# A change to a kernel

A Trainium2 kernel in Tile. Each change is traced through the code before it is run; then its result is given, and at the end why.

## The kernel

This version passes the check below. Parts that the changes do not touch are left out, as marked.

~~~python
from contextlib import ExitStack
import concourse.bass as bass
import concourse.tile as tile
from concourse import mybir
from concourse._compat import with_exitstack
from concourse.masks import make_identity
F32 = mybir.dt.float32
BF16 = mybir.dt.bfloat16
F16 = mybir.dt.float16
I32 = mybir.dt.int32
AF = mybir.ActivationFunctionType
OP = mybir.AluOpType
AX = mybir.AxisListType
P = 128
ALPHA = 0.2
EPS = 1e-5
TILES = 35
GT = 5
PITCH = 36
CHUNK = 15
RUN = 72
KC = 5
def bcast(ap, parts=P):
    return bass.AP(tensor=ap.tensor, offset=ap.offset, ap=[[0, parts], *[list(x) for x in ap.ap]])
@with_exitstack
def kernel_body(ctx: ExitStack, tc: tile.TileContext, x, src, dst, w_heads, b_heads, a_heads,
# ... lines 27 to 29 left out
    N, F = x.shape
    E = src.shape[0]
    H, D = b_heads.shape
    HD = H * D
    R1 = HD + H
    R2 = F + 1
    NE = w1.shape[0]
    KF = F // P
    KH = HD // P
    NB = -(-N // P)
    LAST = N - (NB - 1) * P
    EP = 125
    EC = E // EP
    assert EP * EC == E
    CAP = TILES * P
    PIT = PITCH * P
    SLOTS = NB * PIT + E + RUN
    W = CHUNK * KC
    SEGS = EC // W
    assert SEGS * W == EC and 2 * NB <= P and RUN <= (PITCH - TILES) * P
    CB = 7
    assert NB % CB == 0
    tiles = [TILES] * NB
    mean_tiles = (E - N) * LAST // N + LAST
    tiles[NB - 1] = min(TILES, -(-(mean_tiles + 256) // (P * GT)) * GT)
    RBL = 3
    NCH = -(-NB // RBL)
    ZROW = NB * P
    dram = ctx.enter_context(tc.tile_pool(name="dram", bufs=1, space=bass.MemoryType.DRAM))
    srt = dram.tile([2 * SLOTS, 1], F16, name="srt")
    srow = dram.tile([NB * PIT], BF16, name="srow")
    tab1 = dram.tile([NB * P + 1, R1], F32, name="tab1")
# ... lines 62 to 76 stand in the diff
    nc.gpsimd.iota(iota_e, pattern=[[1, NE]], base=0, channel_multiplier=0, allow_small_or_imprecise_dtypes=True)
    zero = const.tile([1, R1], F32, name="zero")
    nc.vector.memset(zero, 0.0)
    nc.sync.dma_start(tab1[ZROW:, :], zero)
    nc.sync.dma_start(tab2[ZROW:, :], zero[:, :R2])
    dst_idx = [const.tile([P, RBL * PITCH], I32, name=f"dst_idx{c}") for c in range(NCH)]
    sloc = [const.tile([P, RBL * PITCH], F32, name=f"sloc{c}") for c in range(NCH)]
    over_i = const.tile([1, 1], I32, name="over_i")
    s1 = const.tile([P, NB, H], F32, name="s1")
    s2 = const.tile([P, NB, 1], F32, name="s2")
    sel1 = const.tile([P, NB, 3, H], BF16, name="sel1")
    sel2 = const.tile([P, NB, 3, 1], BF16, name="sel2")
    def pieces(pool, to, of, k):
        left = pool.tile([P, NB, k], F32, name=f"left{k}")
        nc.vector.tensor_copy(to[:, :, 0, :], of)
        nc.vector.tensor_sub(left, of, to[:, :, 0, :])
        nc.vector.tensor_copy(to[:, :, 1, :], left)
# ... lines 94 to 99 stand in the diff
    nc.sync.dma_start(src_i, src.rearrange("(p c) -> p c", p=EP))
    dst_i = sp.tile([EP, EC], I32, name="dst_i")
    nc.scalar.dma_start(dst_i, dst.rearrange("(p c) -> p c", p=EP))
    none = sp.tile([P, NB * PITCH], F16, name="none")
    nc.gpsimd.memset(none, 0.0)
    for i in range(2):
        nc.sync.dma_start(srt[i * SLOTS:i * SLOTS + NB * PIT, :].rearrange("(p c) k -> p (c k)", p=P), none)
    block_no = sp.tile([EP, NB, W], F16, name="block_no")
    nc.gpsimd.iota(block_no, pattern=[[1, NB], [0, W]], base=0, channel_multiplier=0,
                   allow_small_or_imprecise_dtypes=True)
    place_no = sp.tile([EP, RUN, W], F16, name="place_no")
    nc.gpsimd.iota(place_no, pattern=[[1, RUN], [0, W]], base=0, channel_multiplier=0,
                   allow_small_or_imprecise_dtypes=True)
    before = sp.tile([P, P], F16, name="before")
    nc.vector.tensor_scalar(before, iota_n, iota_p, None, op0=OP.is_gt)
    eye = sp.tile([P, P], F16, name="eye")
    nc.vector.tensor_copy(eye, ident)
    ones = sp.tile([P, P], F32, name="ones")
    nc.vector.memset(ones, 1.0)
    tmp = sp.tile([EP, EC], I32, name="tmp")
    tmp2 = sp.tile([EP, EC], I32, name="tmp2")
    dig = sp.tile([EP, EC], F16, name="dig")
    nc.vector.tensor_single_scalar(tmp, src_i, 7, op=OP.logical_shift_right)
    nc.vector.tensor_copy(dig, tmp)
    kept = sp.tile([EP, 2, EC], F16, name="kept")
    nc.vector.tensor_scalar(tmp, src_i, P - 1, 3, op0=OP.bitwise_and, op1=OP.logical_shift_left)
    nc.vector.tensor_single_scalar(tmp2, dst_i, 10, op=OP.logical_shift_right)
    nc.vector.scalar_tensor_tensor(kept[:, 0, :], tmp, 8.0, tmp2, op0=OP.add, op1=OP.add)
    nc.vector.tensor_single_scalar(tmp, dst_i, 1023, op=OP.bitwise_and)
# ... lines 129 to 133 left out
    for d in range(1, CHUNK):
        same = sw.tile([EP, SEGS, CHUNK - 1, KC], F16, name="same")
        nc.vector.tensor_tensor(same[:, :, d - 1:, :], digs[:, :, d:, :], digs[:, :, :CHUNK - d, :], op=OP.is_equal)
# ... lines 137 to 139 left out
    nc.vector.tensor_single_scalar(start, iota_p, float(NB), op=OP.is_ge)
    nc.vector.tensor_scalar_mul(start, start, float(SLOTS - NB * PIT))
    nc.vector.scalar_tensor_tensor(start, iota_p, float(PIT), start, op0=OP.mult, op1=OP.add)
# ... lines 143 to 145 left out
    def batches(n, of):
        return [(i, min(i + of, n)) for i in range(0, n, of)]
    for g in range(SEGS):
        cols = slice(g * W, (g + 1) * W)
        here = sw.tile([EP, NB, W], F16, name="here", bufs=1)
        for lo, hi in batches(NB, 25):
            nc.vector.tensor_tensor(here[:, lo:hi], dig[:, None, cols].to_broadcast([EP, hi - lo, W]),
                                    block_no[:, lo:hi], op=OP.is_equal)
        up_ps = bank("ps", "up_ps")
# ... lines 155 to 161 left out
        pos = bank("pt", "pos")
        for lo, hi in batches(NB, 10):
            mine = sw.tile([EP, 10, W], F16, name="mine", bufs=3)
            nc.vector.tensor_mul(
                mine[:, :hi - lo].rearrange("p b (j k) -> p b j k", j=CHUNK),
                here[:, lo:hi].rearrange("p b (j k) -> p b j k", j=CHUNK),
                up[:EP, lo:hi, None, :].to_broadcast([EP, hi - lo, CHUNK, KC]))
            for b in range(lo, hi):
                nc.tensor.matmul(pos[:EP, :W], eye[:EP, :EP], mine[:, b - lo, :], start=(b == 0), stop=(b == NB - 1))
        place = sw.tile([EP, W], F16, name="place")
        nc.vector.tensor_add(place, pos[:EP, :W], left[:, cols])
        slot = sw.tile([EP, RUN, W], F16, name="slot")
        for r0, r1 in batches(RUN, 36):
            nc.vector.tensor_tensor(slot[:, r0:r1], place[:, None, :].to_broadcast([EP, r1 - r0, W]),
                                    place_no[:, r0:r1], op=OP.is_equal)
        what = sw.tile([EP, B2, W], F16, name="what")
        for i in range(2):
            for lo, hi in batches(NB, 25):
                nc.vector.tensor_mul(what[:, i * NB + lo:i * NB + hi], here[:, lo:hi],
                                     kept[:, i, None, cols].to_broadcast([EP, hi - lo, W]))
        c0 = g * KC
        nc.vector.tensor_tensor_scan(end[:B2, 1 + c0:1 + c0 + KC], count[:B2, c0:c0 + KC], count[:B2, c0:c0 + KC],
                                     initial=end[:B2, c0:c0 + 1], op0=OP.add, op1=OP.max)
        to = sw.tile([P, KC], I32, name="to")
        nc.vector.tensor_copy(to[:B2], end[:B2, c0:c0 + KC])
        for k in range(KC):
            run_ps = bank("acc", "run_ps")
# ... lines 189 to 191 left out
            run = sw.tile([P, RUN], F16, name="run", bufs=4)
            nc.scalar.copy(run[:B2], run_ps[:B2, :RUN])
            nc.gpsimd.indirect_dma_start(
                out=srt, out_offset=bass.IndirectOffsetOnAxis(ap=to[:B2, k:k + 1], axis=0),
                in_=run[:B2], in_offset=None)
    most = sp.tile([P, 2], F32, name="most")
    nc.vector.tensor_reduce(most[:NB, :1], count[:NB], axis=AX.X, op=OP.max)
# ... lines 199 to 201 left out
    nc.vector.tensor_single_scalar(room, iota_p, float(NB - 1), op=OP.is_ge)
    nc.vector.tensor_scalar(room, room, float((tiles[NB - 1] - TILES) * P), float(CAP), op0=OP.mult, op1=OP.add)
    nc.vector.tensor_tensor(most[:NB, 1:], most[:NB, 1:], room[:NB], op=OP.is_gt)
    over_ps = bank("pt", "over_ps")
    nc.tensor.matmul(over_ps[:, :2], ones[:NB, :], most[:NB, :], start=True, stop=True)
    over = sp.tile([P, 1], F32, name="over")
    nc.vector.tensor_reduce(over, over_ps[:, :2], axis=AX.X, op=OP.max)
# ... lines 209 to 211 left out
    nc.vector.tensor_scalar(good, over, -1.0, 1.0, op0=OP.mult, op1=OP.add)
    with ExitStack() as hs:
        hp = hs.enter_context(tc.tile_pool(name="h_c", bufs=1))
        hw = hs.enter_context(tc.tile_pool(name="h_w", bufs=2))
        C1 = HD + 2 * H
        wt = hp.tile([P, KF, C1], F32, name="wt")
        nc.scalar.dma_start(wt[:, :, :HD], w_heads.rearrange("(k p) n -> p k n", p=P))
        bias = hp.tile([P, C1], F32, name="bias")
        nc.scalar.dma_start(bias[:, :HD], bcast(b_heads.rearrange("h d -> (h d)")))
        pr = hp.tile([P, H, D], F32, name="pr")
        for i, part in enumerate((a_heads[:, D:], a_heads[:, :D])):
            av = hp.tile([P, H, D], F32, name=f"a_{i}")
            nc.scalar.dma_start(av, bcast(part))
            to = slice(HD + i * H, HD + (i + 1) * H)
            for of in [wt[:, k, :] for k in range(KF)] + [bias]:
                nc.vector.tensor_mul(pr, of[:, :HD].rearrange("p (h d) -> p h d", h=H), av)
                nc.vector.tensor_reduce(of[:, to], pr, axis=AX.X, op=OP.add)
# ... lines 229 to 231 left out
        nc.vector.tensor_copy(rest, bias[:1, :])
# ... lines 233 to 239 left out
        for c0 in range(0, NB, CB):
            xc = hw.tile([P, CB, F], F32, name="xc")
            full = min(CB, N // P - c0)
            if full < CB:
                nc.gpsimd.memset(xc[:, full, :], 0.0)
                nc.sync.dma_start(xc[:LAST, full, :], x[(NB - 1) * P:, :])
            nc.sync.dma_start(xc[:, :full, :], x[c0 * P:(c0 + full) * P, :].rearrange("(b p) f -> p b f", p=P))
            st = hw.tile([P, CB, nc.vector.BN_STATS_DIM], F32, name="st")
            mv = hw.tile([P, CB, 2], F32, name="mv")
            for i in range(CB):
                nc.vector.bn_stats(st[:, i, :], xc[:, i, :])
# ... lines 251 to 256 left out
            nc.vector.scalar_tensor_tensor(shift, mv[:, :, 0], -1.0, rstd, op0=OP.mult, op1=OP.mult)
            for i in range(CB):
                b = c0 + i
                xn = hw.tile([P, F], F32, name="xn")
                nc.scalar.activation(xn, xc[:, i, :], AF.Identity, scale=rstd[:, i:i + 1], bias=shift[:, i:i + 1])
                pt = bank("pt", "pt")
                for k in range(KF):
                    nc.tensor.transpose(pt[:, k * P:(k + 1) * P], xn[:, k * P:(k + 1) * P], ident)
                xt = hw.tile([P, KF, P], F32, name="xt")
                nc.scalar.copy(xt.rearrange("p k n -> p (k n)"), pt[:, :F])
                ph = bank("acc", "ph")
                pk = bank("ps", "pk")
                nc.tensor.matmul(ph, ones3, b3[:, :HD], start=True, stop=False)
                for k in range(KF):
                    nc.tensor.matmul(ph, xt[:, k, :], wt[:, k, :HD], start=False, stop=(k == KF - 1))
                nc.tensor.matmul(pk[:, :2 * H], ones3, b3[:, HD:], start=True, stop=False)
                for k in range(KF):
                    nc.tensor.matmul(pk[:, :2 * H], xt[:, k, :], wt[:, k, HD:], start=False, stop=(k == KF - 1))
                row = hw.tile([P, R1], F32, name="row")
                nc.scalar.copy(row[:, :HD], ph)
                nc.scalar.copy(row[:, HD:], pk[:, :H])
                nc.scalar.copy(s1[:, b, :], pk[:, H:2 * H])
                nc.sync.dma_start(tab1[b * P:(b + 1) * P, :], row)
        nc.sync.dma_start(ssrc1.rearrange("(b p) h -> p b h", p=P), s1)
        pieces(hp, sel1, s1, H)
    for c in range(NCH):
        n = min(RBL, NB - c * RBL) * PITCH
        t0 = c * RBL * PIT
        got = sw.tile([P, 2, P], F16, name="got")
        for i in range(2):
            nc.sync.dma_start(got[:n, i, :], srt[i * SLOTS + t0:i * SLOTS + t0 + n * P, :].rearrange(
                "(t p) k -> t (p k)", p=P))
        num = sw.tile([P, P], I32, name="num")
        nc.vector.tensor_scalar_mul(num[:n], got[:n, 0, :], good[:n])
        own = sw.tile([P, P], I32, name="own")
        nc.vector.tensor_single_scalar(own[:n], num[:n], 3, op=OP.logical_shift_right)
        lf = sw.tile([P, P], F32, name="lf")
        nc.vector.tensor_scalar_add(lf[:n], own[:n], -1.0)
        lb = sw.tile([P, P], BF16, name="lb")
        nc.vector.tensor_copy(lb[:n], lf[:n])
        nc.sync.dma_start(srow[t0:t0 + n * P].rearrange("(t p) -> t p", p=P), lb[:n])
        nc.vector.tensor_single_scalar(num[:n], num[:n], 7, op=OP.bitwise_and)
        df = sw.tile([P, P], F32, name="df")
        nc.vector.scalar_tensor_tensor(df[:n], num[:n], 1024.0, got[:n, 1, :], op0=OP.mult, op1=OP.add)
        void = sw.tile([P, P], F32, name="void")
        nc.vector.tensor_single_scalar(void[:n], lf[:n], 0.0, op=OP.is_lt)
        nc.vector.scalar_tensor_tensor(df[:n], void[:n], float(2 * ZROW), df[:n], op0=OP.mult, op1=OP.add)
        nc.vector.tensor_scalar_min(df[:n], df[:n], float(ZROW))
        pe = bank("pt", "pe")
        nc.tensor.transpose(pe[:, :n], df[:n, :], ident[:n, :n])
        nc.tensor.transpose(pe[:, P:P + n], lf[:n, :], ident[:n, :n])
        nc.vector.tensor_copy(dst_idx[c][:, :n], pe[:, :n])
# ... lines 309 to 386 stand in the diff
        gd = es.enter_context(tc.tile_pool(name=f"any_d{layer}", bufs=1, space=bass.MemoryType.DRAM))
        gc = es.enter_context(tc.tile_pool(name=f"any_c{layer}", bufs=1))
        gw = es.enter_context(tc.tile_pool(name=f"any_w{layer}", bufs=1))
        sums = gd.tile([rows + P, width], F32, name=f"sums{layer}")
        zeros = gc.tile([P, width], F32, name="zeros")
        nc.vector.memset(zeros, 0.0)
        for b in range(NB + 1):
            nc.sync.dma_start(sums[b * P:(b + 1) * P, :], zeros)
        lower = gc.tile([P, P], F32, name="lower")
        nc.vector.tensor_scalar(lower, iota_n, iota_p, None, op0=OP.is_lt)
        with tc.For_i(0, EC, 1) as i:
            si = gw.tile([EP, 1], I32, name="si")
            nc.sync.dma_start(si, src.rearrange("(p c) -> p c", p=EP)[:, bass.ds(i, 1)])
            di = gw.tile([EP, 1], I32, name="di")
            nc.sync.dma_start(di, dst.rearrange("(p c) -> p c", p=EP)[:, bass.ds(i, 1)])
            gt = gw.tile([EP, row], F32, name="gt_any")
            nc.gpsimd.indirect_dma_start(out=gt, out_offset=None, in_=table,
                                         in_offset=bass.IndirectOffsetOnAxis(ap=di, axis=0))
            sg = gw.tile([EP, k], F32, name="sg")
            nc.gpsimd.indirect_dma_start(out=sg, out_offset=None, in_=ssrc,
                                         in_offset=bass.IndirectOffsetOnAxis(ap=si, axis=0))
            nc.vector.tensor_add(sg, sg, gt[:, width:])
            ee = gw.tile([EP, k], F32, name="ee_any")
            edge_weights(gw, ee, sg)
            hv = gt[:, :width].rearrange("p (h d) -> p h d", h=k)
            nc.vector.tensor_mul(hv, hv, ee[:, :, None].to_broadcast([EP, k, width // k]))
            sf = gw.tile([EP, 1], F32, name="sf")
            nc.vector.tensor_copy(sf, si)
            wide = gw.tile([EP, P], F32, name="wide")
            nc.vector.tensor_copy(wide, sf.to_broadcast([EP, P]))
            pt = bank("pt", "pt_any")
            nc.tensor.transpose(pt[:, :EP], wide, ident[:EP, :EP])
            same = gw.tile([EP, EP], F32, name="same")
            nc.vector.tensor_scalar(same, pt[:EP, :EP], sf, None, op0=OP.is_equal)
# ... lines 421 to 423 left out
            nc.vector.tensor_reduce(many, prev, axis=AX.X, op=OP.max)
            to = gw.tile([EP, 1], F32, name="to")
            nc.vector.tensor_scalar(to, iota_p[:EP], float(rows), sf, op0=OP.add, op1=OP.subtract)
            nc.vector.scalar_tensor_tensor(to, to, many, sf, op0=OP.mult, op1=OP.add)
            ti = gw.tile([EP, 1], I32, name="ti")
            nc.vector.tensor_copy(ti, to)
            acc = bank("acc", "acc_any")
            nc.tensor.matmul(acc[:EP, :width], same, gt[:, :width], start=True, stop=True)
            old = gw.tile([EP, width], F32, name="old")
            nc.gpsimd.indirect_dma_start(out=old, out_offset=None, in_=sums,
                                         in_offset=bass.IndirectOffsetOnAxis(ap=ti, axis=0))
            nc.vector.tensor_add(old, old, acc[:EP, :width])
            nc.gpsimd.indirect_dma_start(out=sums, out_offset=bass.IndirectOffsetOnAxis(ap=ti, axis=0),
                                         in_=old, in_offset=None)
        return sums
    def middle(ms):
        mc = ms.enter_context(tc.tile_pool(name="mid_c", bufs=1))
        mw = ms.enter_context(tc.tile_pool(name="mid_w", bufs=2))
        C2 = F + 2
        gam = mc.tile([P, KH], F32, name="gam")
        bet = mc.tile([P, KH], F32, name="bet")
        with nc.allow_non_contiguous_dma(reason="a column of 128 features"):
            nc.scalar.dma_start(gam, g_heads.rearrange("h d -> (h d)").rearrange("(k p) -> p k", p=P))
            nc.scalar.dma_start(bet, beta_heads.rearrange("h d -> (h d)").rearrange("(k p) -> p k", p=P))
        wo = mc.tile([P, KH, C2], F32, name="wo")
        nc.scalar.dma_start(wo[:, :, :F], w_out.rearrange("(k p) n -> p k n", p=P))
        bo = mc.tile([P, C2], F32, name="bo")
        nc.scalar.dma_start(bo[:, :F], bcast(b_out))
        ao = mc.tile([P, 2, F], F32, name="ao")
        nc.scalar.dma_start(ao, bcast(a_out.rearrange("(s f) -> s f", s=2)))
        pr = mc.tile([P, F], F32, name="pr_m")
        for i in range(2):
            for of in [wo[:, k, :] for k in range(KH)] + [bo]:
                nc.vector.scalar_tensor_tensor(pr, of[:, :F], 1.0, ao[:, 1 - i, :], op0=OP.mult, op1=OP.mult,
# ... lines 458 to 464 stand in the diff
        def block_done(b, acc):
            av = acc.rearrange("p (h d) -> p h d", h=H)
            mean = mw.tile([P, H], F32, name="mean")
            nc.vector.tensor_reduce(mean, av, axis=AX.X, op=OP.add)
            nc.vector.tensor_scalar_mul(mean, mean, 1.0 / D)
            hc = mw.tile([P, H, D], F32, name="hc")
# ... lines 471 to 486 stand in the diff
                nc.scalar.activation(ht[:, k, :], pt[:, k * P:(k + 1) * P], AF.Relu, scale=gam[:, k:k + 1],
# ... lines 488 to 497 stand in the diff
            nc.vector.tensor_copy(s2[:, b, :], row[:, R2:])
        return block_done
    def tail(ts):
        BB = 4
        tp = ts.enter_context(tc.tile_pool(name="tok_c", bufs=1))
        tw = ts.enter_context(tc.tile_pool(name="tok_w", bufs=2))
        gam2 = tp.tile([P, F], F32, name="gam2")
        nc.scalar.dma_start(gam2, bcast(g_out))
        bet2 = tp.tile([P, F], F32, name="bet2")
        nc.scalar.dma_start(bet2, bcast(beta_out))
        rws = tp.tile([P, KF, NE], F32, name="rws")
        nc.scalar.dma_start(rws, router.rearrange("(k p) e -> p k e", p=P))
        w1s = tp.tile([P, NE, KF, F], F32, name="w1s")
        nc.scalar.dma_start(w1s, w1.rearrange("e (k p) n -> p e k n", p=P))
        b1s = tp.tile([P, NE, KF], F32, name="b1s")
        nc.scalar.dma_start(b1s, b1)
        b2s = tp.tile([NE, F], F32, name="b2s")
        nc.scalar.dma_start(b2s, b2)
        w2s = tp.tile([P, NE, KF, F], F32, name="w2s")
# ... lines 517 to 523 stand in the diff
                nc.vector.memset(xq[:, full, :], 0.0)
                nc.sync.dma_start(xq[:LAST, full, :], x[(NB - 1) * P:, :])
# ... lines 526 to 532 stand in the diff
            nc.vector.bn_aggr(m2, s6)
# ... lines 534 to 579 stand in the diff
                return tw.tile([P, BB, *dims], F32, name=name)[:, :nb]
            iota_b = iota_e[:, None, :].to_broadcast([P, nb, NE])
            red = scratch("red")
            nc.vector.tensor_reduce(red, logits, axis=AX.X, op=OP.max)
# ... lines 584 to 589 stand in the diff
            tops = []
            for i in range(2):
                top = scratch(f"top{i}")
                nc.vector.tensor_reduce(top, prob, axis=AX.X, op=OP.max)
                eq = scratch(f"eq{i}", NE)
                nc.vector.tensor_tensor(eq, prob, over_experts(top), op=OP.is_equal)
                nc.vector.scalar_tensor_tensor(eq, eq, -float(NE), iota_b, op0=OP.mult, op1=OP.add)
                lowest = scratch(f"lowest{i}")
                nc.vector.tensor_reduce(lowest, eq, axis=AX.X, op=OP.min)
                nc.vector.tensor_scalar_add(lowest, lowest, float(NE))
                one = scratch(f"one{i}", NE)
                nc.vector.tensor_tensor(one, iota_b, over_experts(lowest), op=OP.is_equal)
# ... lines 602 to 607 stand in the diff
            nc.vector.reciprocal(red, red)
# ... lines 609 to 674 stand in the diff
                nc.sync.dma_start(ssrc2.rearrange("(b p) h -> p b h", p=P), s2)
            sums = every_edge(es, 2, tab2, ssrc2, 1, F)
            done, more = tail(es)
            bw = es.enter_context(tc.tile_pool(name="back2", bufs=2))
# ... lines 679 to 685 stand in the diff
    import concourse.bacc as bacc
    from concourse.bass_utils import run_bass_kernel_spmd
    a = {k: np.asarray(v) for k, v in inputs.items()}
    H, D, F = a["L0_gnn_W_heads"].shape
    NE = a["L0_ffn_b1"].shape[0]
    laid = {
        "x": a["x"],
        "src": a["src"],
        "dst": a["dst"],
        "w_heads": a["L0_gnn_W_heads"].transpose(2, 0, 1).reshape(F, H * D),
        "b_heads": a["L0_gnn_b_heads"],
        "a_heads": a["L0_gnn_a_heads"],
        "g_heads": a["L0_gnn_g_heads"],
        "beta_heads": a["L0_gnn_beta_heads"],
        "w_out": a["L0_gnn_W_out"].T,
        "b_out": a["L0_gnn_b_out"],
        "a_out": a["L0_gnn_a_out"],
        "g_out": a["L0_gnn_g_out"],
        "beta_out": a["L0_gnn_beta_out"],
        "router": a["L0_ffn_router_w"].T,
        "w1": a["L0_ffn_w1"],
        "b1": a["L0_ffn_b1"].reshape(NE, F // P, P).transpose(2, 0, 1),
        "w2": a["L0_ffn_w2"],
        "b2": a["L0_ffn_b2"],
    }
    nc = bacc.Bacc("TRN2", target_bir_lowering=False, num_devices=1)
    arrays, args = {}, []
    for name, v in laid.items():
        v = np.ascontiguousarray(v)
        arrays[f"in_{name}_dram"] = v
        args.append(nc.dram_tensor(f"in_{name}_dram", v.shape, mybir.dt.from_np(v.dtype), kind="ExternalInput").ap())
    args.append(nc.dram_tensor("out_dram", a["x"].shape, F32, kind="ExternalOutput").ap())
# ... lines 718 to 721 left out
~~~

## The check

Each version is built for the chip and then run in the instruction-level simulator with its race detector on. The run must end, and the outputs must be finite and agree with the reference within bounds. A version can fail by a data race, a semaphore race, a deadlock, NaN or inf, wrong values, a read of memory that it has not written, or a refusal by the build. The simulator fills memory that was never written with NaN and refuses most reads of bytes that still belong to an earlier tile. Tile gives a tile its slot at its first write; tiles of one tag take their slots in the order in which the code first writes them, while other ready work may be reordered; a deadlock over slots is found when the kernel is built.

## Change 1, to the kernel above

~~~diff
--- before.py
+++ after.py
@@ -62,15 +62,17 @@
     ssrc1 = dram.tile([NB * P, H], F32, name="ssrc1")
     tab2 = dram.tile([NB * P + 1, R2], F32, name="tab2")
     const = ctx.enter_context(tc.tile_pool(name="const", bufs=1))
-    psum = ctx.enter_context(tc.tile_pool(name="psum", bufs=2, space=bass.MemoryType.PSUM))
+    banks = {}
+    def psum_of(stage, es, **bufs):
+        assert sum(bufs.values()) <= 8
+        banks["pool"] = es.enter_context(tc.tile_pool(name=f"psum_{stage}", bufs=1, space=bass.MemoryType.PSUM))
+        banks["bufs"] = bufs
     def bank(tag, name):
-        return psum.tile([P, 512], F32, tag=tag, name=name, bufs=1 if tag in ("ph", "iota") else 2)
+        return banks["pool"].tile([P, 512], F32, tag=tag, name=name, bufs=banks["bufs"][tag])
     ident = const.tile([P, P], F32, name="ident")
     make_identity(nc, ident)
     iota_n = const.tile([P, P], F32, name="iota_n")
     nc.gpsimd.iota(iota_n, pattern=[[1, P]], base=0, channel_multiplier=0, allow_small_or_imprecise_dtypes=True)
-    iota_ps = psum.tile([P, 512], F32, tag="iota", name="iota_ps", bufs=1)
-    nc.vector.tensor_copy(iota_ps[:, :P], iota_n)
     iota_p = const.tile([P, 1], F32, name="iota_p")
     nc.gpsimd.iota(iota_p, pattern=[[0, 1]], base=0, channel_multiplier=1, allow_small_or_imprecise_dtypes=True)
     iota_e = const.tile([P, NE], F32, name="iota_e")
@@ -94,6 +96,7 @@
         nc.vector.tensor_sub(left, left, to[:, :, 1, :])
         nc.vector.tensor_copy(to[:, :, 2, :], left)
     sort = ExitStack()
+    psum_of("sort", sort, acc=2, ps=2, pt=2, ph=1)
     sp = sort.enter_context(tc.tile_pool(name="sort", bufs=1))
     sw = sort.enter_context(tc.tile_pool(name="sort_w", bufs=2))
     src_i = sp.tile([EP, EC], I32, name="src_i")
@@ -309,78 +312,98 @@
         nc.vector.tensor_copy(sloc[c][:, :n], pe[:, P:P + n])
     sort.close()
     def edge_weights(pool, ee, sc):
-        lr = pool.tile(list(sc.shape), F32, name="lr")
+        lr = pool.tile(list(sc.shape), F32, name="lr", bufs=2)
         nc.vector.scalar_tensor_tensor(lr, sc, ALPHA, sc, op0=OP.mult, op1=OP.max)
         nc.scalar.activation(ee, lr, AF.Exp, scale=-1.0)
     def edges(es, layer, table, sel, k, width, block_done, more=None):
         row = width + k
-        eb = es.enter_context(tc.tile_pool(name=f"edge_b{layer}", bufs=6))
-        ew = es.enter_context(tc.tile_pool(name=f"edge_w{layer}", bufs=2))
-        state = {}
-        def first(b, g):
-            rb = eb.tile([P, GT * P], BF16, name="rb")
+        GB = 6 if k > 1 else 8
+        RB = 6
+        eb = es.enter_context(tc.tile_pool(name=f"edge_b{layer}", bufs=1))
+        if k > 1:
+            iota_ps = bank("iota", "iota_ps")
+            nc.vector.tensor_copy(iota_ps[:, :P], iota_n)
+        groups = [(b, g) for b in range(NB) for g in range(tiles[b] // GT)]
+        now = [{} for _ in groups]
+        accs = {}
+        def tile_of(n, name, shape, bufs, dtype=F32):
+            now[n][name] = eb.tile(shape, dtype, name=name, bufs=bufs)
+            return now[n][name]
+        def where(n):
+            b, g = groups[n]
+            return b, b // RBL, (b % RBL) * PITCH + g * GT
+        def sources(n):
+            b, g = groups[n]
             r0 = b * PIT + g * GT * P
-            nc.sync.dma_start(rb, bcast(srow[r0:r0 + GT * P]))
-            c, t0 = b // RBL, (b % RBL) * PITCH + g * GT
-            gt = ew.tile([P, GT, row], F32, name="gt", bufs=4)
+            nc.sync.dma_start(tile_of(n, "rb", [P, GT * P], RB, BF16), bcast(srow[r0:r0 + GT * P]))
+        def gather(n):
+            b, c, t0 = where(n)
+            gt = tile_of(n, "gt", [P, GT, row], GB)
             for j in range(GT):
                 nc.gpsimd.indirect_dma_start(
                     out=gt[:, j, :], out_offset=None, in_=table,
                     in_offset=bass.IndirectOffsetOnAxis(ap=dst_idx[c][:, t0 + j:t0 + j + 1], axis=0))
-            ot = ew.tile([P, GT * P], BF16, name="ot")
-            nc.vector.tensor_scalar(ot, rb, iota_p, None, op0=OP.is_equal)
-            ps = bank("ps", "ps")
+        def one_hot(n):
+            nc.vector.tensor_scalar(tile_of(n, "ot", [P, GT * P], 3, BF16), now[n]["rb"], iota_p, None, op0=OP.is_equal)
+        def source_sums(n):
+            ot = now[n]["ot"]
+            ps = now[n]["ps"] = bank("ps", "ps")
             for j in range(GT):
                 nc.tensor.matmul(ps[:, j * 3 * k:(j + 1) * 3 * k], ot[:, j * P:(j + 1) * P],
-                                 sel[:, b].rearrange("p t k -> p (t k)"), start=True, stop=True)
-            ssum = ps[:, 128:128 + GT * k].rearrange("p (j k) -> p j k", j=GT)
-            nc.vector.tensor_reduce(ssum, ps[:, :GT * 3 * k].rearrange("p (j t k) -> p j k t", j=GT, t=3), axis=AX.X,
-                                    op=OP.add)
-            sc = ew.tile([P, GT, k], F32, name="sc")
-            nc.vector.tensor_add(sc, ssum, gt[:, :, width:])
+                                 sel[:, groups[n][0]].rearrange("p t k -> p (t k)"), start=True, stop=True)
+        def weigh(n):
+            ssum = eb.tile([P, GT, k], F32, name="ssum", bufs=2)
+            nc.vector.tensor_reduce(ssum, now[n]["ps"][:, :GT * 3 * k].rearrange("p (j t k) -> p j k t", j=GT, t=3),
+                                    axis=AX.X, op=OP.add)
+            nc.vector.tensor_add(ssum, ssum, now[n]["gt"][:, :, width:])
             if k > 1:
-                ee = ps[:, 256:256 + GT * k].rearrange("p (j k) -> p j k", j=GT)
+                ee = now[n]["ee"] = bank("ee", "ee")[:, :GT * k].rearrange("p (j k) -> p j k", j=GT)
             else:
-                ee = ew.tile([P, GT, k], F32, name="ee")
-            edge_weights(ew, ee, sc)
-            hot = ew.tile([P, GT, P], F32, name="hot")
+                ee = tile_of(n, "ee", [P, GT, k], 3)
+            edge_weights(eb, ee, ssum)
+        def messages(n):
+            b, c, t0 = where(n)
+            gt, ee = now[n]["gt"], now[n]["ee"]
+            hot = tile_of(n, "hot", [P, GT, P], 3)
             sl = sloc[c][:, t0:t0 + GT]
             if k > 1:
                 nc.vector.tensor_tensor(hot, iota_ps[:, None, :P].to_broadcast([P, GT, P]),
                                         sl[:, :, None].to_broadcast([P, GT, P]), op=OP.is_equal)
-            else:
-                for j in range(GT):
-                    nc.vector.tensor_scalar(hot[:, j, :], iota_n, sl[:, j:j + 1], ee[:, j, :],
-                                            op0=OP.is_equal, op1=OP.mult)
-            return gt, ee, hot
-        def second(b, g, got):
-            gt, ee, hot = got
-            if g == 0:
-                state["acc"] = bank("acc", "acc")
-            acc = state["acc"]
-            if k > 1:
-                msg = ew.tile([P, GT, width], F32, name="msg")
+                msg = tile_of(n, "msg", [P, GT, width], 3)
                 nc.vector.tensor_mul(msg.rearrange("p j (h d) -> p j h d", h=k),
                                      gt[:, :, :width].rearrange("p j (h d) -> p j h d", h=k),
                                      ee[:, :, :, None].to_broadcast([P, GT, k, width // k]))
             else:
-                msg = gt
+                now[n]["msg"] = gt
+                for j in range(GT):
+                    nc.vector.tensor_scalar(hot[:, j, :], iota_n, sl[:, j:j + 1], ee[:, j, :],
+                                            op0=OP.is_equal, op1=OP.mult)
+        def add(n):
+            b, g = groups[n]
             last = tiles[b] // GT - 1
+            if g == 0:
+                accs[b] = bank("acc", "acc")
             for j in range(GT):
-                nc.tensor.matmul(acc[:, :width], hot[:, j, :], msg[:, j, :width], start=(g == 0 and j == 0),
-                                 stop=(g == last and j == GT - 1))
-            if g == last:
-                block_done(b, acc[:, :width])
-        pending = None
-        for b in range(NB):
-            for g in range(tiles[b] // GT):
-                got = first(b, g)
-                if pending is not None:
-                    second(*pending)
-                    if more:
-                        more()
-                pending = (b, g, got)
-        second(*pending)
+                nc.tensor.matmul(accs[b][:, :width], now[n]["hot"][:, j, :], now[n]["msg"][:, j, :width],
+                                 start=(g == 0 and j == 0), stop=(g == last and j == GT - 1))
+            now[n] = None
+            return b if g == last else None
+        stages = [(weigh, 2), (messages, 1), (source_sums, 4), (add, 0), (one_hot, 5), (sources, 5 + RB), (gather, GB)]
+        running = []
+        t = -5 - RB
+        with tc.manual_schedule():
+            while t < len(groups) or running or (more and more(len(groups))):
+                for stage, ahead in stages:
+                    if 0 <= t + ahead < len(groups):
+                        b = stage(t + ahead)
+                        if b is not None:
+                            running.append((t + 2, block_done(b, accs.pop(b)[:, :width])))
+                for of in list(running):
+                    if of[0] <= t and next(of[1], True):
+                        running.remove(of)
+                if more and t < len(groups):
+                    more()
+                t += 1
     def every_edge(es, layer, table, ssrc, k, width):
         row = width + k
         rows = NB * P
@@ -458,7 +481,7 @@
                                                accum_out=of[:, F + i:F + i + 1])
         ones_m = mc.tile([P, P], F32, name="ones_m")
         nc.vector.memset(ones_m, 1.0)
-        pw = bank("pt", "pw")
+        pw = bank("acc", "pw")
         for k in range(KH):
             nc.tensor.matmul(pw[:, :C2], ones_m, wo[:, k, :], start=(k == 0), stop=(k == KH - 1))
         nc.vector.tensor_sub(bo, bo, pw[:, :C2])
@@ -471,16 +494,20 @@
             nc.vector.tensor_sub(hc, av, mean[:, :, None].to_broadcast([P, H, D]))
             sq = mw.tile([P, H, D], F32, name="sq")
             nc.scalar.activation(sq, hc, AF.Square)
+            yield
             rs = mw.tile([P, H], F32, name="rs")
             nc.vector.tensor_reduce(rs, sq, axis=AX.X, op=OP.add)
             nc.vector.tensor_scalar(rs, rs, 1.0 / D, EPS, op0=OP.mult, op1=OP.add)
             nc.scalar.activation(rs, rs, AF.Sqrt)
+            yield
             nc.vector.reciprocal(rs, rs)
             nc.vector.tensor_mul(hc, hc, rs[:, :, None].to_broadcast([P, H, D]))
             hf = hc.rearrange("p h d -> p (h d)")
-            pt = bank("pt", "pt2")
+            pt = bank("mid", "pt2")
             for k in range(KH):
                 nc.tensor.transpose(pt[:, k * P:(k + 1) * P], hf[:, k * P:(k + 1) * P], ident)
+            yield
+            yield
             ht = mw.tile([P, KH, P], F32, name="ht")
             ex = mw.tile([P, KH, P], F32, name="ex")
             for k in range(KH):
@@ -488,10 +515,13 @@
                                      bias=bet[:, k:k + 1])
                 nc.scalar.activation(ex[:, k, :], pt[:, k * P:(k + 1) * P], AF.Exp, scale=gam[:, k:k + 1],
                                      bias=bet[:, k:k + 1])
+            yield
             nc.vector.scalar_tensor_tensor(ht, ex, 1.0, ht, op0=OP.min, op1=OP.add)
-            ph = bank("ph", "ph2")
+            ph = bank("mid", "ph2")
             for k in range(KH):
                 nc.tensor.matmul(ph[:, :C2], ht[:, k, :], wo[:, k, :], start=(k == 0), stop=(k == KH - 1))
+            yield
+            yield
             row = mw.tile([P, C2], F32, name="row2")
             nc.vector.tensor_add(row, ph[:, :C2], bo)
             nc.sync.dma_start(tab2[b * P:(b + 1) * P, :], row[:, :R2])
@@ -517,7 +547,7 @@
         for e in range(NE):
             nc.scalar.dma_start(w2s[:, e], w2[e].rearrange("(k p) n -> p k n", p=P))
         def load_x(c0):
-            xq = tw.tile([P, BB, F], F32, name="xq", bufs=3)
+            xq = tw.tile([P, BB, F], F32, name="xq", bufs=4)
             nb = min(BB, NB - c0)
             full = min(nb, N // P - c0)
             if full < nb:
@@ -526,7 +556,7 @@
             if full:
                 nc.sync.dma_start(xq[:, :full, :], x[c0 * P:(c0 + full) * P, :].rearrange("(b p) f -> p b f", p=P))
             return xq
-        def normed(to, of):
+        def scale_of(of):
             s6 = tw.tile([P, nc.vector.BN_STATS_DIM], F32, name="s6")
             m2 = tw.tile([P, 2], F32, name="m2")
             nc.vector.bn_stats(s6, of)
@@ -534,46 +564,62 @@
             r = tw.tile([P, 1], F32, name="r")
             nc.vector.tensor_scalar_add(r, m2[:, 1:], EPS)
             nc.scalar.activation(r, r, AF.Sqrt)
+            return m2, r
+        def normed(to, of, m2, r):
             nc.vector.reciprocal(r, r)
             nc.vector.tensor_scalar(to, of, m2[:, 0:1], r, op0=OP.subtract, op1=OP.mult)
-        state = {"next": load_x(0)}
+        state = {"next": load_x(0), "credit": 0.0}
         todo = []
         def block_done(b, acc):
             i = b % BB
             c0 = b - i
             nb = min(BB, NB - c0)
             if i == 0:
+                while len(todo) > 1:
+                    more(1)
                 state["x"] = state["next"]
                 if c0 + BB < NB:
                     state["next"] = load_x(c0 + BB)
-                state["tokt"] = tw.tile([P, KF, BB * P], F32, name="tokt")
-                state["logits"] = tw.tile([P, BB, NE], F32, name="logits")
+                state["tokt"] = tw.tile([P, KF, BB * P], F32, name="tokt", bufs=3)
+                state["logits"] = tw.tile([P, BB, NE], F32, name="logits", bufs=3)
             xq, tokt, logits = state["x"], state["tokt"], state["logits"]
+            xc = xq[:, i, :]
+            m2, r = scale_of(acc)
+            yield
             hb = tw.tile([P, F], F32, name="hb")
-            normed(hb, acc)
+            normed(hb, acc, m2, r)
             nc.vector.tensor_mul(hb, hb, gam2)
             nc.vector.tensor_add(hb, hb, bet2)
             ex = tw.tile([P, F], F32, name="ex2")
             nc.scalar.activation(ex, hb, AF.Exp)
+            yield
             nc.vector.tensor_scalar(ex, ex, 1.0, -1.0, op0=OP.min, op1=OP.add)
             nc.vector.scalar_tensor_tensor(ex, hb, 0.0, ex, op0=OP.max, op1=OP.add)
-            xc = xq[:, i, :]
             nc.vector.tensor_add(xc, xc, ex)
+            m2, r = scale_of(xc)
+            yield
             tok = tw.tile([P, F], F32, name="tok")
-            normed(tok, xc)
+            normed(tok, xc, m2, r)
             nc.vector.tensor_add(xc, xc, tok)
             pt = bank("pt", "pt3")
             for k in range(KF):
                 nc.tensor.transpose(pt[:, k * P:(k + 1) * P], tok[:, k * P:(k + 1) * P], ident)
+            yield
+            yield
             nc.scalar.copy(tokt[:, :, i * P:(i + 1) * P], pt[:, :F].rearrange("p (k n) -> p k n", k=KF))
+            yield
             pl = bank("pt", "pl")
             for k in range(KF):
                 nc.tensor.matmul(pl[:, :NE], tokt[:, k, i * P:(i + 1) * P], rws[:, k, :],
                                  start=(k == 0), stop=(k == KF - 1))
+            yield
+            yield
             nc.vector.tensor_copy(logits[:, i, :], pl[:, :NE])
             if i == nb - 1:
-                todo.append(experts(c0, nb, xq, tokt, routes(logits[:, :nb, :], nb)))
-        def routes(logits, nb):
+                comb = tw.tile([P, BB, NE], F32, name="comb")
+                yield from routes(logits[:, :nb, :], nb, comb[:, :nb])
+                todo.append(experts(c0, nb, xq, tokt, comb))
+        def routes(logits, nb, comb):
             def over_experts(v):
                 return v[:, :, None].to_broadcast([P, nb, NE])
             def scratch(name, *dims):
@@ -584,6 +630,7 @@
             nc.vector.tensor_sub(logits, logits, over_experts(red))
             prob = scratch("prob", NE)
             nc.scalar.activation(prob, logits, AF.Exp)
+            yield
             nc.vector.tensor_reduce(red, prob, axis=AX.X, op=OP.add)
             nc.vector.reciprocal(red, red)
             nc.vector.tensor_mul(prob, prob, over_experts(red))
@@ -602,6 +649,7 @@
                 if i == 0:
                     nc.vector.scalar_tensor_tensor(prob, one, -2.0, prob, op0=OP.mult, op1=OP.add)
                 tops.append((top, one))
+                yield
             (t0, o0), (t1, o1) = tops
             nc.vector.tensor_add(red, t0, t1)
             nc.vector.tensor_scalar_max(red, red, 1e-12)
@@ -609,66 +657,101 @@
             for t, o in tops:
                 nc.vector.tensor_mul(t, t, red)
                 nc.vector.tensor_mul(o, o, over_experts(t))
-            comb = tw.tile([P, BB, NE], F32, name="comb")
-            nc.vector.tensor_add(comb[:, :nb], o0, o1)
-            return comb
+            nc.vector.tensor_add(comb, o0, o1)
         def experts(c0, nb, xq, tokt, comb):
             W = nb * P
-            for i in range(nb):
-                pc = bank("ph", "pc")
-                nc.tensor.transpose(pc[:NE, :P], comb[:, i, :], ident)
-                ct = tw.tile([NE, P], F32, name="ct")
-                nc.vector.tensor_copy(ct, pc[:NE, :P])
-                pb2 = bank("iota", "pb2")
-                nc.tensor.matmul(pb2[:, :F], ct, b2s, start=True, stop=True)
-                nc.vector.tensor_add(xq[:, i, :], xq[:, i, :], pb2[:, :F])
-            yield True
-            for e in range(NE):
-                h1 = tw.tile([P, KF, BB * P], F32, name="h1")
-                for f in range(KF):
-                    ph = bank("pt", "ph3")
+            pairs = [(i, min(i + 2, nb)) for i in range(0, nb, 2)]
+            ct = tw.tile([NE, BB * P], F32, name="ct")
+            def combine():
+                pc = bank("ffn", "pc")
+                for i in range(nb):
+                    nc.tensor.transpose(pc[:NE, i * P:(i + 1) * P], comb[:, i, :], ident)
+                return lambda: nc.vector.tensor_copy(ct[:, :W], pc[:NE, :W])
+            def biases(lo, hi):
+                pb2 = bank("ffn", "pb2")
+                for i in range(lo, hi):
+                    nc.tensor.matmul(pb2[:, (i - lo) * F:(i - lo + 1) * F], ct[:, i * P:(i + 1) * P], b2s,
+                                     start=True, stop=True)
+                return lambda: nc.vector.tensor_add(
+                    xq[:, lo:hi, :], xq[:, lo:hi, :], pb2[:, :(hi - lo) * F].rearrange("p (i f) -> p i f", f=F))
+            def inner(e, f, h1):
+                ph = bank("ffn", "ph3")
+                for k in range(KF):
+                    nc.tensor.matmul(ph[:, :W], w1s[:, e, k, f * P:(f + 1) * P], tokt[:, k, :W],
+                                     start=(k == 0), stop=(k == KF - 1))
+                return lambda: nc.scalar.activation(h1[:, f, :W], ph[:, :W], AF.Gelu, bias=b1s[:, e, f:f + 1])
+            def outer(e, lo, hi, h1):
+                py = bank("ffn", "py")
+                for i in range(lo, hi):
                     for k in range(KF):
-                        nc.tensor.matmul(ph[:, :W], w1s[:, e, k, f * P:(f + 1) * P], tokt[:, k, :W],
-                                         start=(k == 0), stop=(k == KF - 1))
-                    nc.scalar.activation(h1[:, f, :W], ph[:, :W], AF.Gelu, bias=b1s[:, e, f:f + 1])
+                        nc.tensor.matmul(py[:, (i - lo) * F:(i - lo + 1) * F], h1[:, k, i * P:(i + 1) * P],
+                                         w2s[:, e, k, :], start=(k == 0), stop=(k == KF - 1))
+                def take():
+                    for i in range(lo, hi):
+                        nc.vector.scalar_tensor_tensor(xq[:, i, :], py[:, (i - lo) * F:(i - lo + 1) * F],
+                                                       comb[:, i, e:e + 1], xq[:, i, :], op0=OP.mult, op1=OP.add)
+                return take
+            def all_steps():
+                yield combine()
+                h1s = {}
+                for e in range(NE + 1):
+                    if e < NE:
+                        h1s[e] = tw.tile([P, KF, BB * P], F32, name="h1")
+                        for f in range(KF):
+                            yield inner(e, f, h1s[e])
+                    for lo, hi in pairs:
+                        if e == 0:
+                            yield biases(lo, hi)
+                        else:
+                            yield outer(e - 1, lo, hi, h1s[e - 1])
+            behind = []
+            for take in all_steps():
+                if len(behind) > 1:
+                    behind.pop(0)()
+                behind.append(take)
                 yield True
-                for i in range(nb):
-                    py = bank(("ph", "iota")[i % 2], "py")
-                    for k in range(KF):
-                        nc.tensor.matmul(py[:, :F], h1[:, k, i * P:(i + 1) * P], w2s[:, e, k, :],
-                                         start=(k == 0), stop=(k == KF - 1))
-                    nc.vector.scalar_tensor_tensor(xq[:, i, :], py[:, :F], comb[:, i, e:e + 1], xq[:, i, :],
-                                                   op0=OP.mult, op1=OP.add)
+            for take in behind:
+                take()
                 yield True
             if c0 + nb == NB:
                 nc.sync.dma_start(out[(NB - 1) * P:, :], xq[:LAST, nb - 1, :])
                 nb -= 1
             if nb:
                 nc.sync.dma_start(out[c0 * P:(c0 + nb) * P, :].rearrange("(b p) f -> p b f", p=P), xq[:, :nb, :])
-        def more(steps=1):
+        def more(steps=None):
+            if steps is None:
+                state["credit"] = min(state["credit"] + 1.5, 2.0)
+                steps = int(state["credit"])
+                state["credit"] -= steps
+            some = bool(todo)
             while todo and steps:
                 if next(todo[0], None):
                     steps -= 1
                 else:
                     todo.pop(0)
+            return some
         return block_done, more
     with ExitStack() as es:
+        psum_of("first", es, acc=2, ps=2, ee=2, mid=1, iota=1)
         edges(es, 1, tab1, sel1, H, HD, middle(es))
         pieces(es.enter_context(tc.tile_pool(name="sel2", bufs=1)), sel2, s2, 1)
     with ExitStack() as es:
+        psum_of("second", es, acc=2, ps=2, ffn=3, pt=1)
         done, more = tail(es)
         edges(es, 2, tab2, sel2, 1, F, done, more)
-        more(NE * 64)
     with tc.If(nc.values_load(over_i[:1, :1], min_val=0, max_val=1) > 0):
         with ExitStack() as es:
+            psum_of("first_any", es, acc=2, pt=2, mid=1)
             sums = every_edge(es, 1, tab1, ssrc1, H, HD)
             done = middle(es)
             bw = es.enter_context(tc.tile_pool(name="back", bufs=2))
             for b in range(NB):
                 got = bw.tile([P, HD], F32, name="got")
                 nc.sync.dma_start(got, sums[b * P:(b + 1) * P, :])
-                done(b, got)
+                for _ in done(b, got):
+                    pass
         with ExitStack() as es:
+            psum_of("second_any", es, acc=1, pt=2, ffn=3)
             gd = es.enter_context(tc.tile_pool(name="any_s", bufs=1, space=bass.MemoryType.DRAM))
             ssrc2 = gd.tile([NB * P, 1], F32, name="ssrc2")
             with nc.allow_non_contiguous_dma(reason="one element of a node"):
@@ -679,7 +762,8 @@
             for b in range(NB):
                 got = bw.tile([P, F], F32, name="got2")
                 nc.sync.dma_start(got, sums[b * P:(b + 1) * P, :])
-                done(b, got)
+                for _ in done(b, got):
+                    pass
                 more(NE * 64)
 def kernel(**inputs):
     import numpy as np
~~~

### Trace

1. The diff in order.
- PSUM pool becomes one per stage through `psum_of`; tag `iota` leaves the start.
- `sort`: acc 2, ps 2, pt 2, ph 1.
- `lr` gets 2 slots; `edges` becomes seven stages under `tc.manual_schedule()`, with tiles rb 6, gt 6 or 8, ot 3, hot 3, msg 3, ee, ssum 2.
- `middle`: `pw` on acc, `pt2` and `ph2` on mid, yields added.
- `tail`: xq 4, tokt 3, logits 3; `block_done` and `routes` become generators; `comb` is created in `block_done` from pool `tw` (2 slots).
- `experts`: tag ffn (3 banks), evacuations held back in `behind`; `more` gets a credit.
- Main part: stage pools, final `more(NE * 64)` removed from the second layer, fallback path drains the generators.

2. PSUM totals. First: 2+2+2+1+1 = 8. Second: 2+2+3+1 = 8. Fallbacks: 5 and 6. Each tile is one 2 KiB bank, and the Trainium skill's PSUM page gives 8 banks per partition. The printed tags used in each stage exist in its dictionary. No printed line of the sort stage uses the tag `ph`; some lines of that stage are left out.

3. Does any edge tile need a slot whose readers are emitted later? Stage n runs at: sources n-11, gather n-GB, one_hot n-5, source_sums n-4, weigh n-2, messages n-1, add n. rb n+6 is written at t = n-5 after `one_hot` of n in the stage list. gt (8) n+8 is written at t = n after `add`. gt (6) in layer 1 was last read at n-1. ps n+2 is written at n-2 after `weigh` n, listed first. hot, msg and ee hold at most two live tiles. All fit.

4. Operands: `hot` in layer 1 reads one PSUM input (`iota_ps`) and one in SBUF; `msg` reads `gt` in SBUF and `ee` in PSUM. The ScalarE write to `ee` is F32. These are legal.

5. Sizes. NB is not printed outright. `NB % CB == 0` with CB = 7 and `2 * NB <= P` leave multiples of 7 up to 63. E is a multiple of 125*75 = 9375; with 35 tiles (4480 edges) per block of 128 nodes, N = 6250 and E = 33*6250 = 206250 = 22*9375 fit, giving NB = 49, LAST = 106. Batches of 25 agree. Then the last block has ceil((3498+256)/640) = 6 groups, the others 7: 342 groups. This is an inference.

6. `middle` generators: a block ending at T runs its first part at T+2, `pt2` at T+4, read at T+6, `ph2` at T+7, read at T+9. The next `pt2` is at T+11, or T+10 before the short last block. The single mid bank is enough. `acc` is released at T+2 against two banks.

7. `tail` generators: part k runs at T+1+k. `pt3` is at T+5, read T+7; `pl` at T+8, read T+10; the next `pt3` at T+11 or later. The one pt bank holds. Part 9 enters `routes`; part 12, at T+13, writes `comb` and appends to `todo`.

8. xq: at the start of quad q, `while len(todo) > 1` leaves at most q-2 (q-1 is appended four steps after this start). Live: q-2, q-1, q, q+1, which is 4. tokt: q-2, q-1, q, which is 3. Both close on that loop.

9. comb has two slots. Comb q is written at T of block 4q+3 plus 13, so experts q-2 must have been emitted. Normally quad q+1 starts at T(4q+4)+2 = T(4q+3)+9 and its `while` empties q-2 first. Is there such a start for the last quad? No: q = 12 holds only block 48, and nothing starts after it.

10. Last quad by numbers. Block 43 ends at t = 307, so experts 10 are appended at t = 320. `more()` runs only under `if more and t < len(groups)`, so at t = 320 to 341: 22 calls, credit 1.5 each, alternately 1 and 2 steps, 33 steps. Experts 9, appended at 292, had 28 calls (42 steps). Experts of a full quad take 1 + 2*NE + 2*(NE+1) + 2 steps: 37 for NE = 8, 21 for NE = 4. NE is not printed. The rate of 1.5 suits 8 (42 against 37); a rate of 1 would serve 4.

11. With NE = 8, four steps of experts 10 remain at t = 341. Block 48 starts at 343, `todo` is just [10], so `while len(todo) > 1` does nothing. Experts 11 are appended at 348. The loop condition `t < len(groups) or running or (more and more(len(groups)))` short-circuits while `running` is nonempty, so no step is emitted. At t = 354 `nc.vector.tensor_add(comb, o0, o1)` is the first write of comb 12 and needs comb 10's slot. The remaining `take` closures of experts 10 read `comb[:, i, e:e + 1]` on VectorE, and they come after that write in code order. Under `manual_schedule`, taken as keeping code order, VectorE waits on its own later instructions: a cycle over slots, found at the build.

12. `behind` in the normal case: three banks live at most, matching ffn = 3. combine is step 0, its copy to `ct` is emitted in step 2, and `biases` reads `ct` at step 3. h1: `inner(e,1)` is four or more steps ahead of `outer(e)` in the middle for two pairs, and two h1 slots hold.

13. `behind` for nb = 1 (quad 12): one pair. At the end come inner(NE-1, 0) = s, inner(NE-1, 1) = s+1, outer(NE-2) = s+2, outer(NE-1) = s+3. After s+2, `behind` holds s+1 and s+2. So the Gelu writing `h1[:, 1, :W]` has not been emitted when `outer` issues its matmul on `h1[:, k, ...]` with k = 1. That half of the tile has no write yet; its bytes belong to an earlier h1. This is a second fault, a read of unwritten or foreign data, independent of NE, met in simulation.

14. Space: layer 1 adds gt 6*5*520*4 = 62 KB if HD = 512, msg 31 KB and small tiles; layer 2 gt 41 KB and xq 16 KB. Both stay well under 208 KiB.

15. Ranking: the cycle over comb (steps 9 to 11) stops the build if NE = 8 and code order holds; the early read in step 13 would surface only in a run. Both rest on NB = 49. The forecast is a deadlock at the build, with the unwritten h1 read as the alternative.

Verdict before the run: it deadlocks (chance of passing: 8 in 100).

### Result

The version deadlocked.

~~~text
DeadlockException: Deadlock detected!
Tile py_42223 (needed by I-42224, InstMatmult from kernel.py::687) is waiting for a slot of tag 'ffn' of pool 'psum_second' (bufs=3); all of that tag's slots are held by py_42080, py_42091, py_42216.
Tile comb_42178 (needed by I-42215, InstTensorTensor from kernel.py::660) is waiting for a slot of tag 'comb' (without tag= or offset=, a tile's tag is its name) of pool 'tok_w' (bufs=2); all of that tag's slots are held by comb_40891, comb_42118.
If the tiles on a line above must be live at the same time, raise bufs= for their tag or give some of them another tag.
  line 802, in kernel: with tile.TileContext(nc) as tc:
~~~

## Trying a fix

Steps 9 to 11 hold: `comb_42178` is comb 12, and `comb_40891` and `comb_42118` are combs 10 and 11. `py_42223` waits behind the held-back takes. Three combs are live, so three slots are needed. Step 13's early h1 read is mended too.

~~~diff
--- before.py
+++ after.py
@@ -617,5 +617,5 @@
             nc.vector.tensor_copy(logits[:, i, :], pl[:, :NE])
             if i == nb - 1:
-                comb = tw.tile([P, BB, NE], F32, name="comb")
+                comb = tw.tile([P, BB, NE], F32, name="comb", bufs=3)
                 yield from routes(logits[:, :nb, :], nb, comb[:, :nb])
                 todo.append(experts(c0, nb, xq, tokt, comb))
@@ -707,5 +707,5 @@
             behind = []
             for take in all_steps():
-                if len(behind) > 1:
+                if len(behind) >= len(pairs):
                     behind.pop(0)()
                 behind.append(take)
~~~

Comb 12 gets a free slot, so the takes of experts 10 can follow it. The cost is one more [P, 4, NE] F32 tile, 128 bytes a partition if NE is 8. With one pair, each take is now emitted one step later, so the last Gelu precedes the outer that reads it; with two pairs nothing changes, and ffn stays at three banks. The fallback path and race detector remain the risk, a moderate one. Chance of passing: 82 in 100.

The patched version passed the check.

The pass confirms that three `comb` slots end the deadlock; no run tested the `behind` line alone, and the patched version was not run on a chip. The patch cures both faults, at the price of one more `comb` slot and, in one-pair quads, a shorter delay before evacuation. The forecast's "one step later" holds only counted from a take's own matmuls: the lag falls from two steps to one, so the take comes earlier than before.

## Why change 1 failed

The rule that decides the case, from the message and the code: a slot is freed only after its tile's last access, read or write, and where `tc.manual_schedule()` keeps an engine's instructions in code order, a reader placed on that engine behind a write that waits for that slot can never run if no other slot of the tag can come free. Before the change, experts had 17 steps with NE = 8 (inferred) and one `more()` per group, and each evacuation directly followed its matmuls, so quad 10 finished before quad 12 wrote its `comb`.

On a chip. The build stops while the instructions are being ordered, so no program exists and nothing reaches a chip.

The trace in hindsight. The forecast of a deadlock was right, and steps 9 to 11 decided it. The message fits the count of step 11 and so supports NE = 8, NB = 49 and the assumed code order, none of which is printed. Step 14 also rests on a size that is not printed. The second fault, of step 13, holds in the code for a quad with one pair, which NB = 49 gives, but no run shows it: the failing build stopped first. In the patched version `len(behind) >= len(pairs)` emits that Gelu before the `outer` that reads its half of `h1`.

To carry over. When a change turns inline work into generators advanced by a tick loop in fixed order, count each tag's live tiles through the drain after the last group as well, where one generator may stop while another still writes. Check too that a delayed evacuation is emitted before the step that reads its result, above all for the short last batch.
